# A change to a kernel

A Trainium2 kernel in raw Bass. Each change is traced through the code before it is run; then its result is given, and at the end why.

## The kernel

This version passes the check below. Parts that the changes do not touch are left out, as marked.

~~~python
from contextlib import ExitStack
import numpy as np
import concourse.bass as bass
from concourse import mybir
from concourse.alu_op_type import AluOpType as ALU
BATCHES, TOKENS, D = 16, 512, 512
P = 128
TT = TOKENS // P
FT = D // P
KT = 4 * FT
PAIRS = KT // 2
SLOTS = 4
STAGE = 6
EPS = 1e-5
NETS = 3
NB = NETS * BATCHES
ORDER = [("x", f) for f in range(FT)]
for _f in range(FT):
    ORDER += [("t", _f), ("s", _f)]
ORDER += [("h", f) for f in range(FT)]
# ... lines 21 to 27 stand in the diff
    x_v = x.rearrange("b (p t) d -> b p t d", t=TT)
    out_v = out.rearrange("b (p t) d -> b p t d", t=TT)
    stats_dram = nc.dram_tensor("token_stats", (2, P, 2 * TT), f32, kind="Internal").ap()
    with ExitStack() as ctx:
        def sb(name, shape, dt=f32):
            return ctx.enter_context(nc.sbuf_tensor(name, shape, dt))
        def sem(name):
            return ctx.enter_context(nc.semaphore(name))
# ... lines 36 to 40 left out
        r_sb = sb("r_sb", [P, TT, D])
# ... lines 42 to 44 left out
        cat_lo = sb("cat_lo", [P, SLOTS, 2, TOKENS], f32r)
        with ExitStack() as prologue:
# ... lines 47 to 55 stand in the diff
            z_sb = before.enter_context(nc.sbuf_tensor("z_sb", [P, FT, TOKENS], f32))
        hid_lo = sb("hid_lo", [P, FT, TOKENS], f32r)
        w1_hi = sb("w1_hi", [P, KT, D], f32r)
        w1_lo = sb("w1_lo", [P, KT, D], f32r)
        w2_hi = sb("w2_hi", [P, FT, D], f32r)
        w2_lo = sb("w2_lo", [P, FT, D], f32r)
        class_tab = sb("class_tab", [P, 2, D], f32r)
        class_bias = sb("class_bias", [P, D], f32r)
        onehot = sb("onehot", [P, TOKENS], f32r)
# ... lines 65 to 71 stand in the diff
        batch_bias = sb("batch_bias", [P, FT, BATCHES])
        row_ids = sb("row_ids", [P, BATCHES * 2 * TT], i32)
# ... lines 74 to 76 left out
        minus_half = sb("minus_half", [P, TT])
        eps_col = sb("eps_col", [P, TT])
# ... lines 79 to 88 left out
        yrs = sb("yrs", [P, TT])
        fst = sb("fst", [P, TT, 6])
# ... lines 91 to 99 stand in the diff
            return v.rearrange("p (a b) -> p a b", b=dims[0]) if dims else v
# ... lines 101 to 117 stand in the diff
        dve_used = sem("dve_used")
        act_used = sem("act_used")
        half_ready = sem("half_ready")
        cols_cleared = sem("cols_cleared")
# ... lines 122 to 126 left out
        sum_lo_done = sem("sum_lo_done")
        tab_hi_done = sem("tab_hi_done")
        tables_ready = sem("tables_ready")
        cols_ready = sem("cols_ready")
# ... lines 131 to 144 stand in the diff
        ids_in = sem("ids_in")
        stats_out = sem("stats_out")
# ... lines 147 to 191 left out
        biased = sem("biased")
        hid_done = sem("hid_done")
        second_done = sem("second_done")
        def wait(eng, s, value):
            if not isinstance(value, int) or value > 0:
                eng.wait_ge(s, value)
        tiles = []
        def add(tensor, row, rows=P):
# ... lines 200 to 216 stand in the diff
            return order.index(n) + 1
        def stage_wait(eng, n):
            eng.wait_ge(stage_in[n % STAGE], 16 * (n // STAGE + 1))
        def released(eng, n):
            if n in PE_TILES:
                eng.wait_ge(pe_used, count(PE_TILES, n))
            if n in ACT_TILES:
                eng.wait_ge(act_used, count(ACT_TILES, n))
            if n in DVE_TILES:
                eng.wait_ge(dve_used, count(DVE_TILES, n))
# ... lines 227 to 230 left out
        def _(sp):
            def load_x(b):
                wait(sp, ymul, TT * b)
                sp.dma_start(x_sb[:, :, :], x_v[b]).then_inc(x_in, 16)
# ... lines 235 to 241 left out
            def spread_stats(b):
# ... lines 243 to 246 left out
                wait(sp, centred, b)
                wait(sp, scaled_ready, b)
# ... lines 249 to 252 left out
            def store(b, t):
                sp.wait_ge(added[t], 16 * (b + 1))
                sp.dma_start(out_v[b][:, t, :], r_sb[:, t, :]).then_inc(stored[t], 16)
            def stage_load(n):
                src, rows_in_tile = tiles[n]
                if n >= STAGE:
                    released(sp, n - STAGE)
# ... lines 260 to 282 stand in the diff
                    load_ids(b + 1)
                    load_xT(b + 1)
                if not first:
# ... lines 286 to 301 left out
        def _(pool):
# ... lines 303 to 307 left out
            def x_rstd(b):
# ... lines 309 to 324 left out
            def spread_first():
# ... lines 326 to 353 left out
            def gather_class(b, t):
                pool.wait_ge(ymul, TT * b + t + 1)
                pool.nop(nofuse=True)
                pool.indirect_dma_start(pw_rows[:, t, 0:D], None, cp[:, :],
                                        bass.IndirectOffsetOnAxis(ap=class_now[:, t:t + 1], axis=0)
                                        ).then_inc(class_rows_in[t], 16)
            def y_rstd(b, t):
                rstd(yaggr, TT * b + t + 1, yve, yve_done, yrs, yrs_done, ymv, slice(t, t + 1), TT * b + t + 1)
            def out_rstd(b, t):
                rstd(faggr, TT * b + t + 1, fve, fve_done, frs, frs_done, fmv, slice(t, t + 1), TT * b + t + 1)
            def add_x(b, t):
                pool.wait_ge(out_ready, TT * b + t + 1)
                pool.nop(nofuse=True)
                pool.dma_start(r_sb[:, t, :], x_v[b][:, t, :], accum_op=ALU.add).then_inc(added[t], 16)
            def sum_low(k):
                pool.wait_ge(sum_hi_done, k + 1)
# ... lines 370 to 405 stand in the diff
                    gather(b + 1, 0)
                    gather(b + 1, 1)
                if not first:
# ... lines 409 to 415 left out
                    class_ids(b + 1)
                if not first:
# ... lines 418 to 425 stand in the diff
                    add_x(b - 1, 1)
# ... lines 427 to 446 left out
        def _(act):
            def sum_first(k):
                n = SUM[k][0]
                stage_wait(act, n)
                wait(act, sum_lo_done, k - 1)
                act.activation(w_sum[k % 2], stage[n % STAGE], ACT.Copy, scale=w_mix[:, 2:3]).then_inc(act_used, 1)
            def sum_high(k):
                act.wait_ge(dve_used, count(DVE_TILES, SUM[k][2]))
                act.activation(w1_hi[:, k, :], w_sum[k % 2], ACT.Copy).then_inc(sum_hi_done, 1)
            def w_high(i):
                n, j = MOD[i - FT], SOURCE[ORDER[i][0]]
                stage_wait(act, n)
                act.activation(w1_hi[:, i, :], stage[n % STAGE], ACT.Copy, scale=w_mix[:, j:j + 1]).then_inc(act_used, 1)
            def w2_high(k):
                stage_wait(act, W2[k])
# ... lines 462 to 471 stand in the diff
                wait(act, used, 6 * (b - 1) + 5 + i)
                act.activation(cat_hi[:, slot(i), :, :], xc[:, 2 * i:2 * i + 2, :], ACT.Copy).then_inc(x_hi_done, 1)
            def ts_high(b, j):
                act.wait_ge(v_done, FT * b + j + 1)
                act.activation(cat_hi[:, slot(TS0 + j), :, :], v_ring[:, slot(TS0 + j), :, :], ACT.Copy).then_inc(ts_hi_done, 1)
            def h_high(b, i):
                act.wait_ge(filled, 6 * b + FT + i + 1)
                act.wait_ge(used, 6 * b + 3 + i)
                act.activation(cat_hi[:, slot(H0 + i), :, :], made_ps[:, :, :], ACT.Copy).then_inc(h_hi_done, 1)
            def y_hat(b, t):
                act.wait_ge(yscaled, TT * b + t + 1)
                act.wait_ge(yrs_done, TT * b + t + 1)
                act.activation(y_sb[:, t, :], y_sb[:, t, :], ACT.Copy, scale=yrs[:, t:t + 1]).then_inc(yhat_done, 1)
            def hidden(b, h):
                act.wait_ge(hid_done, FT * b + h + 1)
                wait(act, second_done, TT * b)
                act.activation(z_sb[:, h, :], hid_ps[:, h, :], ACT.Silu,
                               bias=batch_bias[:, h, bass.ds(b, 1)]).then_inc(z_done, 1)
            def hidden_high(b, i):
                act.wait_ge(z_done, FT * b + 2 * i + 2)
                act.activation(hid_hi[:, 2 * i:2 * i + 2, :], z_sb[:, 2 * i:2 * i + 2, :], ACT.Copy).then_inc(hid_hi_done, 1)
# ... lines 493 to 530 stand in the diff
                x_high(1, 1)
# ... lines 532 to 563 left out
        def _(dve):
            def link(ins):
                links[0] += 1
                ins.then_inc(dve_chain, 1)
                dve.wait_ge(dve_chain, links[0])
            def x_stats(b, t):
                if t == 0:
                    dve.wait_ge(x_in, 16 * (b + 1))
                dve.bn_stats(xst[:, t, :], x_sb[:, t, :]).then_inc(xstat, 1)
                dve.wait_ge(xstat, TT * b + t + 1)
                dve.nop(nofuse=True)
                dve.bn_aggr(xmv[:, t, :], xst[:, t, :]).then_inc(xaggr, 1)
            def x_low(b, i):
                dve.wait_ge(x_hi_done, 2 * b + i + 1)
                dve.tensor_tensor(cat_lo[:, slot(i), :, :], xc[:, 2 * i:2 * i + 2, :],
                                  cat_hi[:, slot(i), :, :].bitcast(f32), ALU.subtract).then_inc(x_lo_done, 1)
# ... lines 580 to 585 left out
            def centre(b):
                dve.wait_ge(x_lo_done, 2 * (b + 1))
                stats_here(b)
                mean = stats_bc[:, :, 0, :].rearrange("q p t -> q t p").unsqueeze(1).to_broadcast([P, FT, TT, P])
                v = xc[:, :, :].rearrange("q f (t p) -> q f t p", t=TT)
                dve.tensor_tensor(v, v, mean, ALU.subtract).then_inc(centred, 1)
# ... lines 592 to 598 stand in the diff
                stats_here(b)
                wait(dve, filled, 6 * (b - 1) + FT)
                dve.scalar_tensor_tensor(scaled[:, :].rearrange("q (t p) -> q t p", t=TT),
                                         ids_sb[:, :].rearrange("q (t p) -> q t p", t=TT), cls_val[:, 0:1],
                                         stats_bc[:, :, 1, :].rearrange("q p t -> q t p"),
                                         ALU.is_equal, ALU.mult).then_inc(scaled_ready, 1)
            def ts_mult(b, j):
# ... lines 606 to 608 left out
                if j < 2:
                    wait(dve, hid_done, FT * b)
# ... lines 611 to 614 left out
            def ts_low(b, j):
                dve.wait_ge(ts_hi_done, FT * b + j + 1)
                dve.tensor_tensor(cat_lo[:, slot(TS0 + j), :, :], v_ring[:, slot(TS0 + j), :, :],
                                  cat_hi[:, slot(TS0 + j), :, :].bitcast(f32), ALU.subtract).then_inc(ts_lo_done, 1)
            def h_low(b, i):
                dve.wait_ge(h_hi_done, 2 * b + i + 1)
                dve.tensor_tensor(cat_lo[:, slot(H0 + i), :, :], made_ps[:, :, :],
                                  cat_hi[:, slot(H0 + i), :, :].bitcast(f32), ALU.subtract).then_inc(h_lo_done, 1)
            def y_mul(b, t):
                dve.wait_ge(rows_in[t], 16 * (b + 1))
                dve.wait_ge(xrs_done, b + 1)
                wait(dve, filled, 6 * b)
                dve.scalar_tensor_tensor(y_sb[:, t, :], x_sb[:, t, :], xmv[:, t, 0:1], pw_rows[:, t, 0:D],
                                         ALU.subtract, ALU.mult).then_inc(ymul, 1)
            def y_add(b, t):
# ... lines 630 to 638 left out
            def y_norm(b, t):
                n = TT * b + t + 1
                dve.wait_ge(yaggr, n)
                dve.wait_ge(class_rows_in[t], 16 * (b + 1))
                dve.scalar_tensor_tensor(y_sb[:, t, :], y_sb[:, t, :], ymv[:, t, 0:1], pw_rows[:, t, 0:D],
                                         ALU.subtract, ALU.mult).then_inc(yscaled, 1)
# ... lines 645 to 668 left out
            def sum_blocks(k):
                dve.wait_ge(act_used, k + 1)
                for j in (1, 2):
                    n = SUM[k][j]
                    stage_wait(dve, n)
                    dve.scalar_tensor_tensor(w_sum[k % 2], stage[n % STAGE], w_mix[:, 2 + j:3 + j], w_sum[k % 2],
                                             ALU.mult, ALU.add).then_inc(dve_used, 1)
                    dve.wait_ge(dve_used, 2 * k + j)
            def w_low(i):
                n, j = MOD[i - FT], SOURCE[ORDER[i][0]]
                dve.wait_ge(act_used, count(ACT_TILES, n))
                dve.scalar_tensor_tensor(w1_lo[:, i, :], stage[n % STAGE], w_mix[:, j:j + 1],
                                         w1_hi[:, i, :].bitcast(f32), ALU.mult, ALU.subtract).then_inc(dve_used, 1)
# ... lines 682 to 686 left out
            def class_columns():
# ... lines 688 to 692 left out
                for cols, at, shift in groups:
                    for base in (HI, AGAIN):
                        dve.tensor_copy(cols[:, :, base + at:base + at + 5], shift).then_inc(cols_ready, 1)
                dve.wait_ge(cols_ready, 6)
                for cols, at, shift in groups:
                    dve.tensor_tensor(cols[:, :, LO + at:LO + at + 5], shift,
                                      cols[:, :, HI + at:HI + at + 5].bitcast(f32),
                                      ALU.subtract).then_inc(cols_ready, 1)
            def class_rows():
                dve.wait_ge(class_summed, 1)
                link(dve.tensor_copy(class_bias[:, :], o_ps[:, 1, :]))
# ... lines 704 to 733 stand in the diff
            links = [0]
            dve.wait_ge(small_in, 16)
            link(dve.reduce_max(w_tmp[:, 1:2], w_mix, AX.X))
            dve.tensor_scalar(w_tmp[:, 0:1], w_tmp[:, 1:2], -1.0, None, ALU.mult).then_inc(mix_max, 1)
            dve.wait_ge(mix_exp, 1)
            link(dve.reduce_sum(w_tmp[:, 2:3], w_mix, AX.X))
            link(dve.reciprocal(w_tmp[:, 3:4], w_tmp[:, 2:3]))
# ... lines 741 to 809 stand in the diff
                y_norm(1, 0)
                y_norm(1, 1)
# ... lines 812 to 870 left out
        def _(pe):
            def nets_hidden(n):
# ... lines 873 to 875 left out
                for h in range(FT):
                    i = n * FT + h
                    for c in parts:
                        depth = tiles[NET[c]][1]
                        ins = pe.matmul(o_ps[:, 0, i * BATCHES:(i + 1) * BATCHES],
                                        stage[NET[c] % STAGE][0:depth, h * P:(h + 1) * P], sT[0:depth, c, :],
                                        start=(c == parts[0]), stop=(c == parts[-1]))
                ins.then_inc(pe_used, len(parts))
            def class_sum(i):
                if i == 0:
                    pe.wait_ge(cols_ready, 9)
                pe.wait_ge(dve_used, count(DVE_TILES, MOD[i]))
                pe.matmul(o_ps[:, 1, :], class_cols[:, i, :], w1_hi[:, FT + i, :], start=(i == 0), stop=False)
                ins = pe.matmul(o_ps[:, 1, :], class_cols[:, i, :], w1_lo[:, FT + i, :], start=False, stop=(i == MODS - 1))
                if i == MODS - 1:
                    ins.then_inc(class_summed, 1)
# ... lines 892 to 920 stand in the diff
                    pe.wait_ge(scaled_ready, b + 1)
                    if isinstance(b, int) and b == 0:
                        pe.wait_ge(tables_ready, 1)
                else:
                    pe.wait_ge(v_done, FT * b + j)
                for i in range(2):
                    ins = pe.matmul(made_ps[:, i, :], class_tab[:, i, j * P:(j + 1) * P], scaled[:, :],
                                    start=True, stop=True)
                ins.then_inc(filled, 1)
            def fill_h(b, i):
# ... lines 931 to 935 left out
                for half in range(2):
                    f = 2 * i + half
# ... lines 938 to 952 stand in the diff
                elif n < H0:
                    pe.wait_ge(ts_lo_done, FT * b + n - TS0 + 1)
            def pair(b, n):
                pair_ready(b, n)
                for k in (2 * n, 2 * n + 1):
                    if isinstance(b, int) and b == 0:
                        pe.wait_ge(dve_used, count(DVE_TILES, MOD[k - FT]))
                    for h in range(FT):
                        ins = first_part(k, h)
                ins.then_inc(used, 1)
            def first_pair(b):
                pair_ready(b, 0)
                pe.wait_ge(onehot_ready, b + 1)
                for h in range(FT):
                    pe.wait_ge(z_done, FT * (b - 1) + h + 1)
                    bias(h, start=True)
                    first_part(0, h)
                    ins = first_part(1, h)
# ... lines 971 to 976 stand in the diff
                        ins = first_part(k, h, start=(k == 0))
                    if k % 2:
                        ins.then_inc(used, 1)
            def half_pair(b, n, half):
                if half == 0:
                    pair_ready(b, n)
                for h in range(FT):
                    ins = first_part(2 * n + half, h)
                if half:
                    ins.then_inc(used, 1)
            def last_pairs(b, h):
                if h == 0:
                    pe.wait_ge(h_lo_done, 2 * b + 1)
                first_part(KT - 4, h)
                first_part(KT - 3, h)
# ... lines 992 to 1001 stand in the diff
                for k in range(FT):
                    pe.matmul(acc, hid_hi[:, k, cols], w2_hi[:, k, :], start=(k == 0), stop=False)
                    pe.matmul(acc, hid_lo[:, k, cols], w2_hi[:, k, :], start=False, stop=False)
# ... lines 1005 to 1045 stand in the diff
                fill(b, 2)
                pair(b, 2)
                second(b - 1, 1)
                fill(b, 3)
# ... lines 1050 to 1067 left out
_NETS = ["mem", "noi", "res"]
def kernel(**inputs):
# ... lines 1070 to 1073 left out
    def put(name, a):
        a = np.ascontiguousarray(a)
        arrays[name] = a
        return nc.dram_tensor(name, a.shape, mybir.dt.from_np(a.dtype), kind="ExternalInput").ap()
    def given(name):
        return np.asarray(inputs[name])
    def cond(name):
        return given("L0_cond_" + name)
    def by_column(ids):
        return ids.reshape(BATCHES, P, TT).transpose(0, 2, 1).reshape(BATCHES, 1, TOKENS)
    def cols(v):
        return v.reshape(FT, P).T
    def turned(tab):
        t = tab.T.reshape(FT, P, -1).transpose(1, 0, 2)
        return np.pad(t, ((0, 0), (0, 0), (0, 5 - t.shape[2]))).reshape(P, -1)
    def features_first(v):
# ... lines 1090 to 1102 stand in the diff
        class_of=class_of,
        b1T=np.concatenate([cols(cond(n + "_b1")) for n in _NETS], axis=1),
# ... lines 1105 to 1116 stand in the diff
    args = dict(
        x=put("x", xs),
        xT=put("xT", xs.reshape(BATCHES, P, TT, FT, P).transpose(0, 4, 3, 2, 1).reshape(BATCHES, P, FT * TOKENS)),
        ids=put("ids", np.where((np.arange(P) % 32 < SCL)[:, None], by_column(cls), by_column(scl))),
        pid=put("pid", np.stack([pathway.reshape(BATCHES, P, TT), cls.reshape(BATCHES, P, TT)], axis=2)
# ... lines 1122 to 1130 stand in the diff
        int_W1=put("int_W1", cond("int_W1")), int_W2=put("int_W2", cond("int_W2")),
        out=nc.dram_tensor("out", (BATCHES, TOKENS, D), mybir.dt.float32, kind="ExternalOutput").ap(),
    )
    build(nc, **args)
    r = run_bass_kernel_spmd(nc, [arrays], core_ids=[0])
    return r.results[0]["out"]
~~~

## The check

Each version is built for the chip and then run in the instruction-level simulator with its race detector on. The run must end, and the outputs must be finite and agree with the reference within bounds. A version can fail by a data race, a semaphore race, a deadlock, NaN or inf, wrong values, a read of memory that it has not written, or a refusal by the build. The simulator fills memory that was never written with NaN and refuses most reads of bytes that still belong to an earlier tile.

## Change 1, to the kernel above

~~~diff
--- before.py
+++ after.py
@@ -21,7 +21,7 @@
 MODS = KT - FT
 TS0, H0 = 2, 6
 HI, LO, AGAIN, SCL = 0, 32, 64, 16
-def build(nc, x, xT, ids, pid, small, small_at, scales, rows, net_vecs, pw, cp, W1s, W2s, int_W1, int_W2, out):
+def build(nc, x, xT, ids, pid, small, small_at, tm_g, ms_g, rows, pw, cp, W1s, W2s, int_W1, int_W2, out):
     f32, f32r, i32 = mybir.dt.float32, mybir.dt.float32r, mybir.dt.int32
     ACT = mybir.ActivationFunctionType
     AX = mybir.AxisListType
@@ -47,9 +47,14 @@
             def scratch(name, shape, dt=f32):
                 return prologue.enter_context(nc.sbuf_tensor(name, shape, dt))
             class_cols = scratch("class_cols", [P, MODS, P], f32r)
-            net_h = scratch("net_h", [NB, D])
             stage_more = scratch("stage_more", [P, 2, D])
-            net_hidT = scratch("net_hidT", [P, NETS * FT, NB])
+            net_hidT = scratch("net_hidT", [P, NETS * FT, BATCHES])
+            net_v = scratch("net_v", [P, FT, NB])
+            net_sq = scratch("net_sq", [P, FT, NB])
+            net_ve = scratch("net_ve", [P, NB])
+            net_rs = scratch("net_rs", [P, NB])
+            net_half = scratch("net_half", [P, NB])
+            mean_of = scratch("mean_of", [P, P])
             mT = scratch("mT", [P, FT, NB])
         hid_hi = sb("hid_hi", [P, FT, TOKENS], f32r)
         with ExitStack() as before:
@@ -65,7 +70,6 @@
         scaled = sb("scaled", [P, TOKENS], f32r)
         ids_sb = sb("ids_sb", [P, TOKENS], i32)
         o_sb = sb("o_sb", [P, 2, D])
-        net_be = sb("net_be", [NB, D])
         rows_bc = sb("rows_bc", [P, 3, D])
         b2_bc, g_bc, be_bc = [rows_bc[:, i, :] for i in range(3)]
         small_sb = sb("small_sb", [P, small.shape[1]])
@@ -91,9 +95,8 @@
         fmv = sb("fmv", [P, TT, 2])
         fve = sb("fve", [P, TT])
         frs = sb("frs", [P, TT])
-        nst = sb("nst", [P, 6])
-        nmv = sb("nmv", [P, 2])
-        nrs = sb("nrs", [P, 2])
+        net_gw = sb("net_gw", [P, FT, NETS])
+        net_bew = sb("net_bew", [P, FT, NETS])
         def part(name, *dims):
             at, n = small_at[name]
             v = small_sb[:, at:at + n]
@@ -101,17 +104,16 @@
         w_mix, ident, cls_val = part("aw"), part("identity"), part("class_of")
         b1_cols, ib1_cols = part("b1T"), part("ib1T")
         sT, shifts = part("sT", BATCHES), part("shifts", 5)
-        stage = [r_sb[:, i, :] for i in range(TT)] + [stage_more[:, 0, :], stage_more[:, 1, :]]
+        net_b2, net_g, net_be = part("net_b2", NETS), part("net_g", NETS), part("net_be", NETS)
+        stage = [r_sb[:, 0, :], r_sb[:, 1, :], stage_more[:, 0, :], stage_more[:, 1, :], r_sb[:, 2, :], r_sb[:, 3, :]]
         w_sum = [y_sb[:, 0, :], y_sb[:, 1, :]]
         tab_raw = y_sb[:, 2:4, :]
-        net_rows = [o_sb[0:NB, 0, :], o_sb[0:NB, 1, :], net_be[:, :]]
         hid_ps = ctx.enter_context(nc.psum_tensor("hid_ps", [P, FT, D], f32))
         made_ps = ctx.enter_context(nc.psum_tensor("made_ps", [P, 2, TOKENS], f32))
         o_ps = ctx.enter_context(nc.psum_tensor("o_ps", [P, 2, D], f32))
         small_in = sem("small_in")
         rows_bc_in = sem("rows_bc_in")
         row_ids_in = sem("row_ids_in")
-        net_rows_in = sem("net_rows_in")
         table_in = sem("table_in")
         stage_in = [sem(f"stage_in{i}") for i in range(STAGE)]
         pe_used = sem("pe_used")
@@ -131,14 +133,15 @@
         class_summed = sem("class_summed")
         class_bias_ready = sem("class_bias_ready")
         net_silu = sem("net_silu")
-        net_stats = sem("net_stats")
-        net_ve = sem("net_ve")
-        net_rs = sem("net_rs")
-        m_rows = sem("m_rows")
-        net_turned = sem("net_turned")
+        tab_cleared = sem("tab_cleared")
+        net_v_done = sem("net_v_done")
+        net_meaned = sem("net_meaned")
+        net_centred = sem("net_centred")
+        net_squared = sem("net_squared")
+        net_var_done = sem("net_var_done")
+        net_ve_done = sem("net_ve_done")
+        net_rs_done = sem("net_rs_done")
         mT_ready = sem("mT_ready")
-        batch_rows = sem("batch_rows")
-        batch_turned = sem("batch_turned")
         batch_bias_ready = sem("batch_bias_ready")
         x_in = sem("x_in")
         xT_in = sem("xT_in")
@@ -200,17 +203,12 @@
             tiles.append((tensor[row:row + rows, :], rows))
             return len(tiles) - 1
         SOURCE = {"h": 0, "t": 1, "s": 5}
+        NET = [add(W1s[0], c * P) for c in range(2)] + [add(W1s[n], 0, W1s[n].shape[0]) for n in (1, 2)]
+        NETW2 = [add(W2s[n], k * P) for n in range(NETS) for k in range(FT)]
         SUM = [[add(int_W1, j * D + k * P) for j in (2, 3, 4)] for k in range(FT)]
-        MOD, NET = [], []
-        for i, (kind, f) in enumerate(ORDER[FT:]):
-            if i == 6:
-                NET += [add(W1s[0], c * P) for c in range(2)]
-                NET += [add(W1s[n], 0, W1s[n].shape[0]) for n in (1, 2)]
-            MOD.append(add(int_W1, SOURCE[kind] * D + f * P))
-        NETW2 = [add(W2s[n], k * P) for n in range(NETS) for k in range(FT)]
+        MOD = [add(int_W1, SOURCE[kind] * D + f * P) for kind, f in ORDER[FT:]]
         W2 = [add(int_W2, k * P) for k in range(FT)]
-        BIAS = [add(int_W1, j * D + k * P) for k in range(FT) for j in (2, 3, 4)]
-        PE_TILES = NET + NETW2 + BIAS
+        PE_TILES = NET + NETW2 + [n for s in SUM for n in s]
         ACT_TILES = [s[0] for s in SUM] + MOD + W2
         DVE_TILES = [n for s in SUM for n in s[1:]] + MOD + W2
         def count(order, n):
@@ -260,23 +258,23 @@
                 sp.dma_start(stage[n % STAGE][0:rows_in_tile, :], src).then_inc(stage_in[n % STAGE], 16)
             sp.dma_start(small_sb[:, :], small).then_inc(small_in, 16)
             for n in range(len(tiles)):
-                if n == 3:
+                if n == NETW2[0]:
+                    sp.wait_ge(tab_cleared, 1)
+                    for base in (HI, LO, AGAIN):
+                        sp.dma_start(tab_raw[base:base + 5, 0, :], tm_g).then_inc(table_in, 16)
+                        sp.dma_start(tab_raw[base + SCL:base + SCL + 3, 1, :], ms_g).then_inc(table_in, 16)
+                if n == NETW2[9]:
+                    load_x(0)
+                if n == SUM[0][0]:
                     load_xT(0)
-                if n == 6:
-                    load_x(0)
-                if n == 9:
                     load_ids(0)
-                    sp.dma_start(tab_raw, scales).then_inc(table_in, 16)
                     sp.dma_start(row_ids[:, :], pid).then_inc(row_ids_in, 16)
-                if n == NETW2[0]:
-                    for i in range(3):
-                        sp.dma_start(net_rows[i], net_vecs[:, i, :]).then_inc(net_rows_in, 16)
-                    sp.dma_start(rows_bc[:, :, :], rows.partition_broadcast(P)).then_inc(rows_bc_in, 16)
                 if n == W2[0]:
                     load_x(1)
                     load_xT(1)
                     load_ids(1)
                 stage_load(n)
+            sp.dma_start(rows_bc[:, :, :], rows.partition_broadcast(P)).then_inc(rows_bc_in, 16)
             def chunk(b, first=False, last=False):
                 if not (first or last):
                     load_x(b + 1)
@@ -370,36 +368,35 @@
                 pool.tensor_tensor(w1_lo[:, k, :], w_sum[k % 2], w1_hi[:, k, :].bitcast(f32),
                                    ALU.subtract).then_inc(sum_lo_done, 1)
             def net_rstd():
-                pool.wait_ge(net_stats, 1)
-                pool.tensor_tensor(nrs[0:NB, 0:1], nmv[0:NB, 1:2], eps_col[0:NB, 0:1], ALU.add).then_inc(net_ve, 1)
-                pool.wait_ge(net_ve, 1)
-                pool.tensor_tensor(nrs[0:NB, 1:2], nrs[0:NB, 0:1], minus_half[0:NB, 0:1], ALU.pow).then_inc(net_rs, 1)
+                pool.wait_ge(net_ve_done, 1)
+                pool.tensor_tensor(net_rs[:, :], net_ve[:, :], net_half[:, :], ALU.pow).then_inc(net_rs_done, 1)
+            pool.memset(tab_raw, 0.0).then_inc(tab_cleared, 1)
             pool.memset(class_cols[:, :, :].bitcast(f32), 0.0).then_inc(cols_cleared, 1)
-            pool.memset(net_hidT[:, :, :], 0.0).then_inc(cols_cleared, 1)
+            pool.memset(mean_of[:, :], 1.0 / D).then_inc(cols_cleared, 1)
             pool.memset(minus_half[:, :], -0.5).then_inc(half_ready, 1)
+            pool.memset(net_half[:, :], -0.5).then_inc(half_ready, 1)
             pool.memset(eps_col[:, :], EPS).then_inc(half_ready, 1)
             pool.memset(split_by[:, :], 4097.0).then_inc(half_ready, 1)
-            pool.wait_ge(half_ready, 3)
-            sum_low(0)
-            sum_low(1)
+            pool.wait_ge(half_ready, 4)
+            pool.wait_ge(tab_hi_done, 1)
+            pool.tensor_tensor(class_tab[LO:LO + 32, :, :], tab_raw[LO:LO + 32, :, :],
+                               class_tab[LO:LO + 32, :, :].bitcast(f32), ALU.subtract).then_inc(tables_ready, 1)
+            pool.wait_ge(tables_ready, 1)
+            x_rstd(0)
+            spread_first()
+            net_rstd()
+            pool.wait_ge(net_rs_done, 1)
+            for k in range(FT):
+                sum_low(k)
             pool.wait_ge(row_ids_in, 16)
             path_ids(0)
             class_ids(0)
             for t in range(TT):
                 gather(0, t)
-            sum_low(2)
-            x_rstd(0)
-            spread_first()
-            sum_low(3)
-            pool.wait_ge(tab_hi_done, 1)
-            pool.wait_ge(sum_lo_done, FT)
-            pool.tensor_tensor(class_tab[LO:LO + 32, :, :], tab_raw[LO:LO + 32, :, :],
-                               class_tab[LO:LO + 32, :, :].bitcast(f32), ALU.subtract).then_inc(tables_ready, 1)
-            for half in range(2):
-                for t in (2 * half, 2 * half + 1):
-                    gather_class(0, t)
-                for t in (2 * half, 2 * half + 1):
-                    y_rstd(0, t)
+            for t in range(TT):
+                gather_class(0, t)
+            for t in range(TT):
+                y_rstd(0, t)
             def chunk(b, first=False, last=False):
                 if not last:
                     path_ids(b + 1)
@@ -418,8 +415,6 @@
                     out_rstd(b - 1, 0)
                     add_x(b - 1, 0)
                     out_rstd(b - 1, 1)
-                if first:
-                    net_rstd()
                 if not last:
                     x_rstd(b + 1)
                 if not first:
@@ -462,10 +457,8 @@
                 act.activation(w2_hi[:, k, :], stage[W2[k] % STAGE], ACT.Copy).then_inc(act_used, 1)
             def nets_silu():
                 act.wait_ge(pe_used, count(PE_TILES, NET[-1]))
-                act.wait_ge(cols_cleared, 2)
                 for i in range(NETS * FT):
-                    n = i // FT
-                    act.activation(net_hidT[:, i, n * BATCHES:(n + 1) * BATCHES], o_ps[:, 0, i * BATCHES:(i + 1) * BATCHES],
+                    act.activation(net_hidT[:, i, :], o_ps[:, 0, i * BATCHES:(i + 1) * BATCHES],
                                    ACT.Silu, bias=b1_cols[:, i:i + 1]).then_inc(net_silu, 1)
             def x_high(b, i):
                 act.wait_ge(xT_in, 16 * (b + 1))
@@ -493,38 +486,38 @@
             act.wait_ge(mix_max, 1)
             act.activation(w_mix, w_mix, ACT.Exp, bias=w_tmp[:, 0:1]).then_inc(mix_exp, 1)
             act.wait_ge(mix_ready, 1)
+            act.wait_ge(table_in, 16 * 6)
+            act.activation(class_tab[:, :, :], tab_raw, ACT.Copy).then_inc(tab_hi_done, 1)
+            nets_silu()
+            x_high(0, 0)
             sum_first(0)
+            x_high(0, 1)
             sum_first(1)
             sum_high(0)
-            x_high(0, 0)
             sum_first(2)
             sum_high(1)
-            act.wait_ge(table_in, 16)
-            act.activation(class_tab[:, :, :], tab_raw, ACT.Copy).then_inc(tab_hi_done, 1)
             sum_first(3)
             sum_high(2)
-            x_high(0, 1)
             sum_high(3)
-            w_high(4)
-            w_high(5)
             def first_chunk():
+                w_high(4)
+                w_high(5)
+                w_high(6)
                 ts_high(0, 0)
-                w_high(6)
                 w_high(7)
+                w_high(8)
                 ts_high(0, 1)
-                w_high(8)
                 w_high(9)
+                w_high(10)
                 ts_high(0, 2)
-                y_hat(0, 0)
-                y_hat(0, 1)
-                nets_silu()
-                w_high(10)
                 w_high(11)
+                w_high(12)
                 ts_high(0, 3)
-                for i in range(12, KT):
-                    w_high(i)
-                y_hat(0, 2)
-                y_hat(0, 3)
+                w_high(13)
+                w_high(14)
+                for t in range(TT):
+                    y_hat(0, t)
+                w_high(15)
                 h_high(0, 0)
                 x_high(1, 0)
                 h_high(0, 1)
@@ -592,7 +585,8 @@
             def onehots(b):
                 dve.wait_ge(ids_in, 16 * (b + 1))
                 if isinstance(b, int) and b == 1:
-                    dve.wait_ge(biased, 1)
+                    dve.wait_ge(biased, FT - 1)
+                    dve.wait_ge(hid_done, 1)
                 else:
                     wait(dve, used, 6 * (b - 1) + 1)
                 dve.tensor_scalar(onehot[:, :], ids_sb[:, :], cls_val[:, 0:1], None, ALU.is_equal).then_inc(onehot_ready, 1)
@@ -704,30 +698,35 @@
                 dve.tensor_tensor(class_bias[AGAIN:AGAIN + 32, :], o_ps[AGAIN:AGAIN + 32, 1, :],
                                   class_bias[AGAIN:AGAIN + 32, :].bitcast(f32),
                                   ALU.subtract).then_inc(class_bias_ready, 1)
-            def nets_stats():
+            def net_cols(v):
+                return v.unsqueeze(3).to_broadcast([P, FT, NETS, BATCHES])
+            def by_net(v):
+                return v.rearrange("p f (n b) -> p f n b", b=BATCHES)
+            def nets_weights():
+                mix = w_mix[:, 2:2 + NETS].unsqueeze(1).to_broadcast([P, FT, NETS])
+                link(dve.tensor_tensor(net_gw[:, :, :], net_g, mix, ALU.mult))
+                link(dve.tensor_tensor(net_bew[:, :, :], net_be, mix, ALU.mult))
+            def nets_centre():
                 dve.wait_ge(pe_used, count(PE_TILES, NETW2[-1]))
-                dve.wait_ge(net_rows_in, 16 * 3)
-                link(dve.tensor_tensor(net_h[:, :], o_ps[0:NB, 0, :], net_rows[0], ALU.add))
-                link(dve.bn_stats(nst[0:NB, :], net_h[:, :]))
-                dve.bn_aggr(nmv[0:NB, :], nst[0:NB, :]).then_inc(net_stats, 1)
-            def nets_norm():
-                dve.wait_ge(net_rs, 1)
-                link(dve.tensor_scalar(net_h[:, :], net_h[:, :], nmv[0:NB, 0:1], nrs[0:NB, 1:2],
-                                       ALU.subtract, ALU.mult))
-                link(dve.tensor_tensor(net_h[:, :], net_h[:, :], net_rows[1], ALU.mult))
-                dve.tensor_tensor(net_h[:, :], net_h[:, :], net_rows[2], ALU.add).then_inc(m_rows, 1)
-            def nets_weigh():
-                dve.wait_ge(net_turned, 1)
-                turned = o_ps[:, 0, 0:FT * NB].rearrange("p (k q) -> p k q", q=NB)
-                for n in range(NETS):
-                    cols = slice(BATCHES * n, BATCHES * (n + 1))
-                    dve.tensor_scalar(mT[:, :, cols], turned[:, :, cols], w_mix[:, 2 + n:3 + n], None,
-                                      ALU.mult).then_inc(mT_ready, 1)
-            def batch_copy():
+                dve.tensor_tensor(by_net(net_v[:, :, :]), by_net(hid_ps[:, :, 0:NB]), net_cols(net_b2),
+                                  ALU.add).then_inc(net_v_done, 1)
+                dve.wait_ge(net_v_done, 1)
+                dve.wait_ge(net_meaned, 1)
+                mean = o_ps[:, 1, 0:NB].unsqueeze(1).to_broadcast([P, FT, NB])
+                dve.tensor_tensor(net_v[:, :, :], net_v[:, :, :], mean, ALU.subtract).then_inc(net_centred, 1)
+                dve.wait_ge(net_centred, 1)
+                dve.tensor_tensor(net_sq[:, :, :], net_v[:, :, :], net_v[:, :, :], ALU.mult).then_inc(net_squared, 1)
+                dve.wait_ge(net_var_done, 1)
+                dve.tensor_scalar(net_ve[:, :], o_ps[:, 1, 2 * NB:3 * NB], EPS, None, ALU.add).then_inc(net_ve_done, 1)
+            def nets_finish():
+                dve.wait_ge(net_rs_done, 1)
+                rs = net_rs[:, :].unsqueeze(1).to_broadcast([P, FT, NB])
+                link(dve.tensor_tensor(net_v[:, :, :], net_v[:, :, :], rs, ALU.mult))
+                link(dve.tensor_tensor(by_net(net_v[:, :, :]), by_net(net_v[:, :, :]), net_cols(net_gw[:, :, :]), ALU.mult))
+                dve.tensor_tensor(by_net(mT[:, :, :]), by_net(net_v[:, :, :]), net_cols(net_bew[:, :, :]),
+                                  ALU.add).then_inc(mT_ready, 1)
+            def add_b1():
                 dve.wait_ge(pe_used, len(PE_TILES))
-                dve.tensor_copy(net_h[0:BATCHES, :], o_ps[0:BATCHES, 1, :]).then_inc(batch_rows, 1)
-            def add_b1():
-                dve.wait_ge(batch_turned, 1)
                 for h in range(FT):
                     dve.tensor_scalar(batch_bias[:, h, :], o_ps[:, 0, h * BATCHES:(h + 1) * BATCHES],
                                       ib1_cols[:, h:h + 1], None, ALU.add).then_inc(batch_bias_ready, 1)
@@ -741,69 +740,66 @@
             dve.tensor_scalar(w_mix, w_mix, w_tmp[:, 3:4], None, ALU.mult).then_inc(mix_ready, 1)
             dve.wait_ge(mix_ready, 1)
             def first_chunk():
-                sum_blocks(0)
-                sum_blocks(1)
-                x_low(0, 0)
-                sum_blocks(2)
+                nets_weights()
+                class_columns()
                 for t in range(TT):
                     x_stats(0, t)
+                nets_centre()
+                x_low(0, 0)
+                nets_finish()
+                sum_blocks(0)
+                x_low(0, 1)
+                sum_blocks(1)
+                sum_blocks(2)
+                onehots(0)
                 sum_blocks(3)
-                x_low(0, 1)
-                class_columns()
-                onehots(0)
                 centre(0)
                 ts_mult(0, 0)
                 w_low(4)
                 w_low(5)
                 ts_low(0, 0)
                 w_low(6)
+                w_low(7)
                 ts_mult(0, 1)
-                w_low(7)
+                add_b1()
+                ts_low(0, 1)
+                w_low(8)
+                w_low(9)
                 dve.wait_ge(sum_lo_done, FT)
                 dve.wait_ge(tables_ready, 1)
                 y_mul(0, 0)
                 y_mul(0, 1)
-                ts_low(0, 1)
-                w_low(8)
                 ts_mult(0, 2)
-                w_low(9)
+                y_mul(0, 2)
+                y_mul(0, 3)
+                ts_low(0, 2)
+                w_low(10)
+                w_low(11)
                 y_add(0, 0)
                 y_add(0, 1)
-                ts_low(0, 2)
-                y_norm(0, 0)
-                y_norm(0, 1)
-                w_low(10)
                 ts_mult(0, 3)
-                w_low(11)
-                y_mul(0, 2)
-                y_mul(0, 3)
+                y_add(0, 2)
                 ts_low(0, 3)
-                w_low(12)
-                y_add(0, 2)
-                w_low(13)
                 y_add(0, 3)
-                w_low(14)
-                y_norm(0, 2)
-                w_low(15)
-                y_norm(0, 3)
+                for t in range(TT):
+                    y_norm(0, t)
+                for i in range(12, KT):
+                    w_low(i)
+                x_stats(1, 0)
+                x_stats(1, 1)
+                h_low(0, 0)
+                x_stats(1, 2)
+                x_stats(1, 3)
                 class_rows()
-                h_low(0, 0)
-                for t in range(TT):
-                    x_stats(1, t)
-                nets_stats()
+                h_low(0, 1)
                 x_low(1, 0)
-                h_low(0, 1)
-                nets_norm()
+                x_low(1, 1)
                 for k in range(FT):
                     w2_low(k)
-                nets_weigh()
-                onehots(1)
-                x_low(1, 1)
-                centre(1)
-                batch_copy()
                 y_mul(1, 0)
                 y_mul(1, 1)
-                add_b1()
+                onehots(1)
+                centre(1)
                 dve.wait_ge(rows_bc_in, 16)
                 y_add(1, 0)
                 y_add(1, 1)
@@ -892,29 +888,35 @@
             def nets_output(i):
                 if i == 0:
                     pe.wait_ge(net_silu, NETS * FT)
+                n, k = i // FT, i % FT
                 stage_wait(pe, NETW2[i])
-                pe.matmul(o_ps[0:NB, 0, :], net_hidT[:, i, :], stage[NETW2[i] % STAGE], start=(i == 0),
-                          stop=(i == NETS * FT - 1)).then_inc(pe_used, 1)
-            def nets_turn():
-                pe.wait_ge(m_rows, 1)
-                for k in range(FT):
-                    ins = pe.transpose(o_ps[:, 0, k * NB:(k + 1) * NB], net_h[:, k * P:(k + 1) * P], ident[0:NB, 0:NB])
-                ins.then_inc(net_turned, 1)
+                for f in range(FT):
+                    ins = pe.matmul(hid_ps[:, f, n * BATCHES:(n + 1) * BATCHES],
+                                    stage[NETW2[i] % STAGE][:, f * P:(f + 1) * P], net_hidT[:, i, :],
+                                    start=(k == 0), stop=(k == FT - 1))
+                ins.then_inc(pe_used, 1)
+            def nets_moments():
+                pe.wait_ge(cols_cleared, 2)
+                pe.wait_ge(net_v_done, 1)
+                for f in range(FT):
+                    ins = pe.matmul(o_ps[:, 1, 0:NB], mean_of[:, :], net_v[:, f, :], start=(f == 0), stop=(f == FT - 1))
+                ins.then_inc(net_meaned, 1)
+                pe.wait_ge(net_squared, 1)
+                for f in range(FT):
+                    ins = pe.matmul(o_ps[:, 1, 2 * NB:3 * NB], mean_of[:, :], net_sq[:, f, :],
+                                    start=(f == 0), stop=(f == FT - 1))
+                ins.then_inc(net_var_done, 1)
             def batch_sum(i):
                 if i == 0:
-                    pe.wait_ge(mT_ready, NETS)
-                    pe.wait_ge(class_bias_ready, 1)
+                    pe.wait_ge(mT_ready, 1)
                 k, j = i // NETS, i % NETS
-                stage_wait(pe, BIAS[i])
-                pe.matmul(o_ps[0:BATCHES, 1, :], mT[:, k, BATCHES * j:BATCHES * (j + 1)],
-                          stage[BIAS[i] % STAGE], start=(i == 0),
-                          stop=(i == NETS * FT - 1)).then_inc(pe_used, 1)
-            def batch_turn():
-                pe.wait_ge(batch_rows, 1)
-                for k in range(FT):
-                    ins = pe.transpose(o_ps[:, 0, k * BATCHES:(k + 1) * BATCHES],
-                                       net_h[0:BATCHES, k * P:(k + 1) * P], ident[0:BATCHES, 0:BATCHES])
-                ins.then_inc(batch_turned, 1)
+                stage_wait(pe, SUM[k][j])
+                for f in range(FT):
+                    ins = pe.matmul(o_ps[:, 0, f * BATCHES:(f + 1) * BATCHES],
+                                    stage[SUM[k][j] % STAGE][:, f * P:(f + 1) * P],
+                                    mT[:, k, BATCHES * j:BATCHES * (j + 1)], start=(i == 0 and f == 0),
+                                    stop=(i == NETS * FT - 1), skip_group_check=True)
+                ins.then_inc(pe_used, 1)
             def fill(b, j):
                 if j == 0:
                     wait(pe, h_lo_done, 2 * b)
@@ -938,15 +940,15 @@
                     for t in range(TT):
                         ins = pe.transpose(made_ps[:, half, t * P:(t + 1) * P], y_sb[:, t, f * P:(f + 1) * P], ident)
                 ins.then_inc(filled, 1)
-            def first_part(k, h, start=False):
+            def first_part(k, h, start=False, stop=False):
                 hi, lo = cat_hi[:, slot(k // 2), k % 2, :], cat_lo[:, slot(k // 2), k % 2, :]
                 cols = slice(h * P, (h + 1) * P)
                 acc = hid_ps[:, h, :]
                 pe.matmul(acc, w1_hi[:, k, cols], hi, start=start, stop=False)
                 pe.matmul(acc, w1_hi[:, k, cols], lo, start=False, stop=False)
-                return pe.matmul(acc, w1_lo[:, k, cols], hi, start=False, stop=(k == KT - 1))
-            def bias(h, start):
-                return pe.matmul(hid_ps[:, h, :], class_bias[:, h * P:(h + 1) * P], onehot[:, :], start=start, stop=False)
+                return pe.matmul(acc, w1_lo[:, k, cols], hi, start=False, stop=stop)
+            def bias(h, start=False, stop=False):
+                return pe.matmul(hid_ps[:, h, :], class_bias[:, h * P:(h + 1) * P], onehot[:, :], start=start, stop=stop)
             def pair_ready(b, n):
                 if n < TS0:
                     pe.wait_ge(x_lo_done, 2 * b + n + 1)
@@ -971,6 +973,10 @@
                 ins.then_inc(used, 1)
             def x_pairs():
                 for k in range(FT):
+                    for j in range(NETS):
+                        batch_sum(NETS * k + j)
+                    if k == FT - 1:
+                        fill(0, 0)
                     pe.wait_ge(sum_lo_done, k + 1)
                     pe.wait_ge(x_lo_done, k // 2 + 1)
                     for h in range(FT):
@@ -992,10 +998,19 @@
                 if h == 0:
                     pe.wait_ge(h_lo_done, 2 * b + 2)
                 first_part(KT - 2, h)
-                first_part(KT - 1, h).then_inc(hid_done, 1)
+                if h == 0 and isinstance(b, int) and b == 0:
+                    first_part(KT - 1, h, stop=False)
+                    pe.wait_ge(class_bias_ready, 1)
+                    for i in range(1, FT):
+                        bias(i).then_inc(biased, 1)
+                    bias(0, stop=True).then_inc(hid_done, 1)
+                else:
+                    first_part(KT - 1, h, stop=True).then_inc(hid_done, 1)
             def second(b, t):
                 if t == 0:
                     pe.wait_ge(hid_lo_done, 2 * (b + 1))
+                    if isinstance(b, int) and b == 0:
+                        pe.wait_ge(dve_used, len(DVE_TILES))
                 wait(pe, o_done, TT * b + t - 1)
                 cols = slice(t * P, (t + 1) * P)
                 acc = o_ps[:, t % 2, :]
@@ -1005,41 +1020,34 @@
                     ins = pe.matmul(acc, hid_hi[:, k, cols], w2_lo[:, k, :], start=False, stop=(k == FT - 1))
                 ins.then_inc(second_done, 1)
             def first_chunk():
+                for n in range(NETS):
+                    nets_hidden(n)
+                for i in range(NETS * FT):
+                    nets_output(i)
+                nets_moments()
                 x_pairs()
-                fill(0, 0)
                 fill(0, 1)
                 pair(0, 2)
                 fill(0, 2)
                 pair(0, 3)
-                for n in range(NETS):
-                    nets_hidden(n)
                 fill(0, 3)
                 pair(0, 4)
                 for i in range(8):
                     class_sum(i)
+                pair(0, 5)
                 fill_h(0, 0)
-                pair(0, 5)
                 for i in range(8, MODS):
                     class_sum(i)
                 fill_h(0, 1)
-                for i in range(NETS * FT):
-                    nets_output(i)
-                pe.wait_ge(class_bias_ready, 1)
                 for h in range(FT):
-                    ins = bias(h, start=False)
-                ins.then_inc(biased, 1)
-                last_pairs(0, 0)
-                last_pairs(0, 1)
-                nets_turn()
-                last_pairs(0, 2)
-                for i in range(NETS * FT):
-                    batch_sum(i)
-                last_pairs(0, 3)
-                batch_turn()
-                pe.wait_ge(dve_used, len(DVE_TILES))
+                    last_pairs(0, h)
             def chunk(b):
-                fill(b, 0)
-                first_pair(b)
+                if isinstance(b, int) and b == 1:
+                    first_pair(b)
+                    fill(b, 0)
+                else:
+                    fill(b, 0)
+                    first_pair(b)
                 fill(b, 1)
                 pair(b, 1)
                 second(b - 1, 0)
@@ -1090,13 +1098,13 @@
         t = v.T
         t = np.pad(t, ((0, -len(t) % P), (0, 0)))
         return t.reshape(-1, P, BATCHES).transpose(1, 0, 2).reshape(P, -1)
+    def net_columns(v):
+        return np.stack([cols(cond(n + v)) for n in _NETS], axis=2).reshape(P, -1)
     class_of = np.full((P, 1), -1.0, np.float32)
-    scales = np.zeros((P, 2, D), np.float32)
     for base in (HI, LO, AGAIN):
-        for i, (name, at) in enumerate((("tm_g", base), ("ms_g", base + SCL))):
+        for name, at in (("tm_g", base), ("ms_g", base + SCL)):
             n = len(cond(name))
             class_of[at:at + n, 0] = np.arange(n)
-            scales[at:at + n, i] = cond(name)
     pieces = dict(
         aw=np.broadcast_to(cond("aw"), (P, 6)),
         identity=np.eye(P, dtype=np.float32),
@@ -1105,12 +1113,12 @@
         ib1T=cols(cond("int_b1")),
         sT=np.concatenate([features_first(given(n)) for n in ("cond_512", "cond_64", "fside_Bx32_0")], axis=1),
         shifts=np.concatenate([turned(cond(n)) for n in ("tm_b", "ms_b", "cp_b")], axis=1),
+        net_b2=net_columns("_b2"), net_g=net_columns("_g"), net_be=net_columns("_be"),
     )
     small_at, at = {}, 0
     for name, piece in pieces.items():
         small_at[name] = (at, piece.shape[1])
         at += piece.shape[1]
-    net_vecs = np.stack([np.stack([cond(n + v) for v in ("_b2", "_g", "_be")]) for n in _NETS])
     cls, scl = given("itok_BxS_0_4"), given("mask_BxS_ik0")
     pathway = given("itok_BxS_0_999")
     xs = given("x")
@@ -1122,9 +1130,8 @@
                 .transpose(1, 0, 2, 3).reshape(P, BATCHES * 2 * TT)),
         cp=put("cp", cond("cp_g")),
         small=put("small", np.concatenate(list(pieces.values()), axis=1)), small_at=small_at,
-        scales=put("scales", scales),
+        tm_g=put("tm_g", cond("tm_g")), ms_g=put("ms_g", cond("ms_g")),
         rows=put("rows", np.stack([cond("int_b2"), cond("int_g"), cond("int_be")])),
-        net_vecs=put("net_vecs", np.repeat(net_vecs, BATCHES, axis=0)),
         pw=put("pw", np.concatenate([cond("pw_g"), cond("pw_b")], axis=1)),
         W1s=[put(n + "_W1", cond(n + "_W1")) for n in _NETS],
         W2s=[put(n + "_W2", cond(n + "_W2")) for n in _NETS],
~~~

### Trace

1. Hunks in order.
   - `build` takes `tm_g, ms_g`; `scales` and `net_vecs` go.
   - Prologue scratch: `net_h` goes, `net_hidT` shrinks, and `net_v`, `net_sq`, `net_ve`, `net_rs`, `net_half`, `mean_of` arrive.
   - `net_be`, `nst`, `nmv`, `nrs` go; `net_gw`, `net_bew` come.
   - `stage` is reordered.
   - Semaphores are exchanged.
   - Tile order becomes NET 0-3, NETW2 4-15, SUM 16-27, MOD 28-39, W2 40-43; BIAS goes and PE reads SUM.
   - SP prologue loads move, with six table DMAs.
   - Pool: new memsets, the table early, `net_rstd` before `sum_low`.
   - ACT: `nets_silu` early, new `w_high` order.
   - DVE: `onehots(1)` wait, column-form net statistics, new order.
   - PE: nets first (`hid_ps`, `o_ps`), `batch_sum` in `x_pairs`, class bias in `last_pairs(0, 0)`, `second` wait, `chunk(1)` order.
   - Host: net columns packed into `small`.

2. Scratch overlay. In bytes per partition: 6144 + 4096 + 768 + 768 + 768 + 192·3 + 512 + 768 = 14400. The prologue closes before `hid_hi` (8192) and `z_sb`/`hid_lo` (8192) are allocated, so all scratch fits in those 16384 bytes and `w1_hi` is not overlaid. The first write there is `hidden(0, 0)`, after `hid_done` 1. Before that increment PE has run every `class_sum` (the last waits for `w_low(15)`), every `batch_sum` and the moments. Their inputs carry the Pool and DVE readers transitively. `stage_more` is slots 2 and 3; W2 tiles 40-43 fall in slots 4, 5, 0, 1, all `r_sb`. The last users of slots 2 and 3 are tiles 38 and 39, covered by `w_low(14)` and `w_low(15)`. No live byte is overwritten.

3. Counters. `pe_used`: nets 2+1+1 = 4, outputs 12, batch sums 12, total 28 = `len(PE_TILES)`. Tile 16 is released at `pe_used` 17 and `act_used` 1; tile 28 at `act_used` 5 and `dve_used` 9. These match ACT order (four `sum_first`, then `w_high(4..15)`) and DVE order (eight sum blocks, then `w_low(4..15)`).

4. Does the prologue cycle? Tiles 4-5 follow `tab_cleared`, Pool's first memset. Tile 15 needs tile 9 released by `nets_output(5)`, which needs `net_silu` 12; ACT gets there after `table_in` 96, all six DMAs issued before tile 4. Then `load_x(0)` at n=13 feeds `x_stats`, which precede `nets_centre`. Pool's `net_rstd` sits behind `x_rstd(0)` and `spread_first`, whose visible feeder is `x_stats`; the body of `spread_first` is left out. `nets_finish` follows, giving `mT_ready`, and `batch_sum(0)` releases tile 16 so tile 22 can load. `x_low(0, 0)` before `nets_finish` needs `load_xT(0)` at n=16, issued before anything depends on `mT`. No loop.

5. Middle trips. At k=3 `x_pairs` runs `batch_sum(9..11)`, then `fill(0, 0)` waits for `scaled_ready`. DVE produces it in `onehots(0)` after `sum_blocks(2)`, whose tiles 22-24 could load once tiles 16-18 were released at k=0; tiles 25-27 need `batch_sum(3..5)`. `w_high(10)` (tile 34) needs `w_low(4)`; `w_high(15)` (tile 39) needs `w_low(9)`. `y_hat` precedes `w_high(15)`, and the `y_norm` calls precede `w_low(12)`, so neither waits backwards. `class_sum(8)` needs `w_low(12)`, which needs only `w_high(12)`. Those edges all point forward.

6. Net outputs in PSUM. `nets_output` writes `hid_ps[:, f, 16n:16n+16]` with `start=(k == 0)`; n is outermost, so a later start clears bits only over finished columns, whose data stay, as the Trainium skill's PSUM page states. DVE adds `net_b2` into `net_v`, and PE reuses `hid_ps` only after `net_v_done`. Each 2 KiB bank lends 48 columns. The add has one PSUM input.

7. Moments in `o_ps` bank 1. The mean is read by the instruction raising `net_centred`; PE waits `net_squared`, after that read, before writing columns 96:144. DVE waits `net_var_done` before reading them. `class_sum(0)` returns to the bank only after `dve_used` counts later DVE work. Collision closed.

8. `batch_sum` starts only at i=0, f=0. Do f=1..3 accumulate on stale `o_ps` bank 0 data? M is 128, so that start clears the bits of the whole bank in all four quadrants; the disjoint columns overwrite first, then add. `nets_silu` has finished reading, since PE waited `net_silu` 12. The result read is `add_b1` after `pe_used` 28; the next bank-0 write, `second(0, 0)`, waits for `dve_used` 32, issued later on DVE.

9. Arithmetic. The output partition is the feature f·128+p. `mean_of` of 1/D contracted over p and summed over f gives the mean on every partition; variance is from squared centred values plus EPS. Gains and shifts are multiplied by `w_mix[2+n]`, matching the raw SUM blocks j = 2, 3, 4. `net_columns` stacks nets innermost, as `part(..., NETS)` reads. Values agree with the old path.

10. Tables. The memset covers all of `tab_raw`, six disjoint row DMAs follow, and ACT waits the full 96. `y_mul(0, 2)` overwrites `y_sb[:, 2]` only after `tables_ready`. The row counts of `tm_g` and `ms_g` (5 and 3 needed) are not printed; the padding to 5 agrees with the first.

11. Class bias. `bias(1..3)` raise `biased` to 3 and `bias(0)` raises `hid_done` 1. `onehots(1)` waits for both, so all four `onehot` reads are finished. `class_rows` precedes it on DVE and needs `class_sum` only. `first_pair(1)` needs `onehot_ready` 2, `x_lo_done` 3 and `z_done`; `fill(1, 0)` needs `scaled_ready` 2. DVE's `y_mul(1, 0)` needs `filled` 6, already given by `fill_h(0, 1)`. Ordering holds.

12. `nets_hidden` is now PE's first work and reads `sT` in `small_sb`. Is `small_in` waited for? The printed lines of that function show no such wait, but three lines of it and the PE body's tail are left out. Formerly `sum_lo_done` ordered it transitively. The question stays undecided by the printed code.

13. Weighing. Every printed chain closes: overlay, slots, PSUM banks, groups and counters. The riskiest new access is PE's first read of `sT`, whose guard lies in unseen lines; among visible ones it is the reuse of `hid_ps` after the nets, closed by `pe.wait_ge(net_v_done, 1)`. The forecast is a pass, with a data race on `small_sb` as the main alternative.

Verdict before the run: it passes the check (chance of passing: 73 in 100).

### Result

The version passed the check. It also gave the right result on a Trainium2 chip.

## Why change 1 passed

A near version deadlocked:

~~~text
DeadlockException: Deadlock detected!
simulate(): machine quiescent with 18 timeline(s) still parked — deadlock:
  core 0 I-1291: parked on SemWait { wait: SyncWait { sync_type: semaphore, id: 135, ant_name: Some("batch_summed"), wait_mode: sem_ge_imm, wait_value: Some(1), wait_reg: None }, receive_overhead_ns: 7 }
  core 0 I-152: parked on SemWait { wait: SyncWait { sync_type: semaphore, id: 111, ant_name: Some("dve_used"), wait_mode: sem_ge_imm, wait_value: Some(13), wait_reg: None }, receive_overhead_ns: 0 }
[cut]
~~~

From that version to this one (the hunks that bear on the fault; 4 others are left out):

~~~diff
--- before.py
+++ after.py
@@ -142,5 +142,4 @@
         net_ve_done = sem("net_ve_done")
         net_rs_done = sem("net_rs_done")
-        batch_summed = sem("batch_summed")
         mT_ready = sem("mT_ready")
         batch_bias_ready = sem("batch_bias_ready")
@@ -728,5 +727,5 @@
                                   ALU.add).then_inc(mT_ready, 1)
             def add_b1():
-                dve.wait_ge(batch_summed, 1)
+                dve.wait_ge(pe_used, len(PE_TILES))
                 for h in range(FT):
                     dve.tensor_scalar(batch_bias[:, h, :], o_ps[:, 0, h * BATCHES:(h + 1) * BATCHES],
~~~

The easiest place to break is `add_b1`. It sits on DVE ahead of `ts_low(0, 1)` and `w_low(8)`, so an unmet wait there stops the kernel. Here it waits for `pe_used` at `len(PE_TILES)`, which is 4 + 12 + 12 = 28. PE supplies the last 12 from `batch_sum`, in `x_pairs` before `fill(0, 0)`. Those sums need `mT_ready` and the SUM tiles, whose loading needs DVE work no later than `sum_blocks(1)`; the `first_part` calls between them also wait for `sum_lo_done` 3 and `x_lo_done` 2, which need `sum_blocks(2)` and `x_low(0, 1)`. All of it precedes `add_b1`.

The near version waited `dve.wait_ge(batch_summed, 1)`. Its diff removes the declaration and the wait but no increment. Lines that both versions share cannot hold one either, because the name is no longer defined here, and the 4 hunks left out are marked as not bearing on the fault. The semaphore stayed at 0, and I-1291, likely on DVE, parked on it.

By then DVE had issued the eight instructions of the four `sum_blocks` calls and `w_low(4)` to `w_low(7)`: `dve_used` 12. The thirteenth is `w_low(8)`, behind the wait. I-152, parked on 13, is likely SP releasing tile 32 so that tile 38 can load.

The deciding rule comes from code and message: a wait needs an increment that can be reached without passing that wait. The near version on a chip: not run. This version gave the right result on a chip.

The trace in hindsight. Step 3 decided it with "total 28", and step 8 put `add_b1` behind that count; neither checked that PE gets there without DVE passing `add_b1`.



Step 5's "needs only `w_high(12)`" holds for the instruction's own wait alone: on DVE `w_low(12)` also stands behind four `y_norm` calls that wait on `class_rows_in`.

Step 8's "`dve_used` 32" is false: `DVE_TILES` holds 8 + 12 + 4 = 24.

Steps 4, 10 and 12 left doubts on unprinted lines or shapes: `spread_first`, the table row counts, and the guard on `sT`. The pass settles them for this program.

To carry over. When a semaphore wait is renamed or moved, find the line that increments that very name, add up its value, and check that the incrementing engine reaches it without needing work queued behind the wait.
